# A change to a kernel

A Trainium2 kernel in raw Bass. Each change is traced through the code before it is run; then its result is given, and at the end why.

## The inputs

From the reference program:

~~~python
kernel_name = 'mk_pixart_seq_d2_seqx_r4_7b0447'
~~~

The reference program's inputs, by name, type and shape:

~~~text
x: float32 [8, 112, 256]
ctx_1024: float32 [8, 375, 256]
cond_1024: float32 [8, 256]
L0_xcond_Wq: float32 [256, 256]
L0_xcond_bq: float32 [256]
L0_xcond_Wkv: float32 [256, 512]
L0_xcond_bkv: float32 [512]
L0_xcond_Wp: float32 [256, 256]
L0_xcond_bp: float32 [256]
L0_xcond_Wss_q: float32 [256, 512]
L0_xcond_bss_q: float32 [512]
L0_xcond_Wss_kv: float32 [256, 512]
L0_xcond_bss_kv: float32 [512]
L1_xcond_ada_w: float32 [256, 1536]
L1_xcond_ada_b: float32 [1536]
L1_xcond_qkv_w: float32 [256, 768]
L1_xcond_qkv_b: float32 [768]
L1_xcond_self_o_w: float32 [256, 256]
L1_xcond_self_o_b: float32 [256]
L1_xcond_norm2_g: float32 [256]
L1_xcond_norm2_b: float32 [256]
L1_xcond_q_w: float32 [256, 256]
L1_xcond_q_b: float32 [256]
L1_xcond_kv_w: float32 [256, 512]
L1_xcond_kv_b: float32 [512]
L1_xcond_cross_o_w: float32 [256, 256]
L1_xcond_cross_o_b: float32 [256]
L1_xcond_mlp_w1: float32 [256, 1024]
L1_xcond_mlp_b1: float32 [1024]
L1_xcond_mlp_w2: float32 [1024, 256]
L1_xcond_mlp_b2: float32 [256]
~~~

## The kernel

This version passes the check below. Parts that the changes do not touch are left out, as marked.

~~~python
from contextlib import ExitStack
import numpy as np
import concourse.bass as bass
from concourse import mybir
F32 = mybir.dt.float32
BF16 = mybir.dt.bfloat16
ALU = mybir.AluOpType
ACT = mybir.ActivationFunctionType
AX_X = mybir.AxisListType.X
P = 128
B, T, L, C = 8, 112, 375, 256
H, D = 16, 16
CH = C // P
HC = P // D
# ... lines 15 to 18 left out
SCALE = float(D) ** -0.5
TERMS_K = [0, 1, 0, 1, 2, 0]
TERMS_Q = [0, 0, 1, 1, 0, 2]
NTERM = len(TERMS_K)
WIDE = B * T + P - T
QUAD = 4
DEEP = NTERM * D
# ... lines 26 to 28 left out
def wait(eng, sem, count):
    if isinstance(count, int) and count <= 0:
        return
    eng.wait_ge(sem, count)
def wait_all(eng, pairs):
    for sem, count in pairs:
        eng.wait_ge(sem, count)
class Parts:
    def __init__(self, tensor, vector, scalar, gpsimd, sync, **more):
        self.tensor, self.vector, self.scalar, self.gpsimd, self.sync = tensor, vector, scalar, gpsimd, sync
        self.more = more
class Room:
    def __init__(self, space):
        self.space, self.at = space, 0
# ... lines 43 to 65 left out
def allocate(nc, ctx, dram):
    sh = Shared()
    def sb(name, shape, dt=F32):
        return ctx.enter_context(nc.sbuf_tensor(name, shape, dt))
    sh.dram = dram
    sh.bank = [ctx.enter_context(nc.psum_tensor(f"bank{i}", [P, 512], F32)) for i in range(8)]
    sh.ident = sb("ident", [P, P])
    sh.ident_bf = sb("ident_bf", [P, P], BF16)
    sh.x = sb("x_tokens", [T, B, C])
    sh.ctx = sb("ctx_tokens", [P, B, NT, C])
    sh.ctx_mean = sb("ctx_mean", [P, B, NT])
    sh.ctx_rstd = sb("ctx_rstd", [P, B, NT])
    sh.silu_t = sb("silu_t", [P, CH, B])
    sh.mod = sb("mod", [P, len(MODS), CH, B])
    gates = [sb(f"gate{g}", [P, B * C]) for g in range(2)]
    sh.gate_space = gates
    sh.gate = [g[0:T, :].rearrange("t (b c) -> t b c", c=C) for g in gates]
    sh.wq0 = sb("wq0", [P, CH, C])
    sh.wkv0 = sb("wkv0", [P, CH, 2 * C])
    sh.wo0 = sb("wo0", [P, CH, C])
    sh.wqkv1 = sb("wqkv1", [P, CH, 3 * C])
    sh.wo1 = sb("wo1", [P, CH, C])
    sh.wq2 = sb("wq2", [P, CH, C])
    sh.wkv2 = sb("wkv2", [P, CH, 2 * C])
    sh.wo2 = sb("wo2", [P, CH, C])
    sh.bcol = sb("bias_columns", [P, 8, CH])
    sh.bhid = sb("bias_hidden", [P, HID // P])
    sh.brow = sb("bias_rows", [P, 7, C])
    sh.q_all = sb("q_stack_all", [AUG, H, WIDE], BF16)
    k_space = sb("k_stack_all", [P, H, WIDE], BF16)
    sh.k_all = k_space[0:AUG]
    mod_w = k_space[:, :, :].rearrange("p h n -> p (h n)").bitcast(F32)
    sh.wss = mod_w[:, 0:CH * 4 * C].rearrange("p (k n) -> p k n", k=CH)
    sh.ctx_t = [mod_w[:, i * CH * L:(i + 1) * CH * L].rearrange("p (c n) -> p c n", c=CH) for i in range(4)]
    at = 4 * CH * L
    sh.w1 = mod_w[:, at:at + CH * HID].rearrange("p (k n) -> p k n", k=CH)
    sh.w2 = mod_w[:, at + CH * HID:at + 2 * CH * HID].rearrange("p (k n) -> p k n", n=C)
    sh.wada = mod_w[:, at:at + CH * 6 * C].rearrange("p (k n) -> p k n", k=CH)
    sh.v_space = sb("v_all", [P, B * H * (D + 1)])
    sh.v_all = sh.v_space[0:T, :].rearrange("t (b h e) -> t b h e", b=B, h=H)
    sh.k_space = sb("k_stack", [P, 2 * H * NT * P // 2])
    stack = Room(sh.k_space)
    sh.k_st = [stack.take([AUG, H, NT * P], BF16) for i in range(2)]
    sh.v_sb = [sb(f"v_tokens{i}", [P, NT, H, D + 1]) for i in range(2)]
    return sh
BIAS_COLS = ["bq0", "bk0", "bq1", "bk1", "g2", "b2", "bq2", "bk2"]
BIAS_ROWS = ["bv0", "bp0", "bv1", "bo1", "bv2", "bo2", "bmlp2"]
def load(nc, sh, ctx, sems, ins):
    def sb(name, shape, dt=F32):
        return ctx.enter_context(nc.sbuf_tensor(name, shape, dt))
    cond, e, den, sig, silu = (sb(n, [B, C]) for n in ("cond", "cond_exp", "cond_den", "cond_sig", "cond_silu"))
    stats = sb("ctx_stats", [P, B, NT, 6])
    mv = sb("ctx_mv", [P, B, NT, 2])
    veps = sb("ctx_veps", [P, B, NT])
    half = sb("ctx_half", [P, B, NT])
    bmod = sb("bmod0", [P, 4, CH])
    cond_in, ctx_zero, zeroed, ident_set, half_set = (
        sems.new(n) for n in ("cond_in", "ctx_zero", "zeroed", "ident_set", "half_set"))
    exp_done, silu_step, silu_ready, silu_t_psum, silu_t_ready, mod_psum = (
        sems.new(n) for n in ("exp_done", "silu_step", "silu_ready", "silu_t_psum", "silu_t_ready", "mod_psum"))
    stats_done, aggr_done, veps_done = (sems.new(n) for n in ("stats_done", "aggr_done", "veps_done"))
    sh.mod_in = sems.new("mod_in")
    sh.x_in = sems.new("x_in")
    sh.wq_in = sems.new("wq_in")
    sh.ctx_in = sems.new("ctx_in")
    sh.w_in = sems.new("w_in")
    sh.ada_in = sems.new("ada_in")
    sh.late_in = sems.new("late_in")
    sh.mod_done = sems.new("mod_done")
    sh.ctx_stats_done = sems.new("ctx_stats_done")
    sh.consts_done = sems.new("consts_done")
    def chunks(w):
        return w.rearrange("(k p) n -> p k n", p=P)
    def col(v):
        return v.rearrange("(k p) -> p k", p=P)
    def sync(sp):
        sp.dma_start(cond[:, :], ins["cond_1024"]).then_inc(cond_in, 16)
        sp.dma_start(sh.wss[:, :, 0:2 * C], chunks(ins["L0_xcond_Wss_q"])).then_inc(sh.mod_in, 16)
        sp.dma_start(sh.x[:, 0:QUAD, :], ins["x"][0:QUAD].rearrange("b n c -> n b c")).then_inc(sh.x_in, 16)
        sp.dma_start(sh.x[:, QUAD:B, :], ins["x"][QUAD:B].rearrange("b n c -> n b c")).then_inc(sh.x_in, 16)
        sp.dma_start(sh.wss[:, :, 2 * C:4 * C], chunks(ins["L0_xcond_Wss_kv"])).then_inc(sh.mod_in, 16)
        with nc.allow_non_contiguous_dma(reason="biases, a few KB in all"):
            for m, v in enumerate([ins["L0_xcond_bss_q"][0:C], ins["L0_xcond_bss_q"][C:2 * C],
# ... lines 149 to 157 stand in the diff
            sp.dma_start(sh.ctx[0:rows, :, t, :],
                         ins["ctx_1024"][:, t * P:t * P + rows, :].rearrange("b p c -> p b c")).then_inc(sh.ctx_in, 16)
        sp.dma_start(sh.wkv0[:, :, :], chunks(ins["L0_xcond_Wkv"])).then_inc(sh.w_in, 16)
        sp.dma_start(sh.wo0[:, :, :], chunks(ins["L0_xcond_Wp"])).then_inc(sh.w_in, 16)
        for i, v in enumerate([ins["L0_xcond_bkv"][C:2 * C], ins["L0_xcond_bp"], ins["L1_xcond_qkv_b"][2 * C:3 * C],
                               ins["L1_xcond_self_o_b"], ins["L1_xcond_kv_b"][C:2 * C], ins["L1_xcond_cross_o_b"],
                               ins["L1_xcond_mlp_b2"]]):
            sp.dma_start(sh.brow[:, i, :], v.partition_broadcast(P)).then_inc(sh.w_in, 16)
        with nc.allow_non_contiguous_dma(reason="biases, a few KB in all"):
            for n, v in (("bk0", ins["L0_xcond_bkv"]), ("bk2", ins["L1_xcond_kv_b"])):
                for k in range(CH):
                    sp.dma_start(sh.bcol[:, BIAS_COLS.index(n), k:k + 1],
                                 v[k * P:(k + 1) * P].rearrange("(h d) -> d h", d=D)).then_inc(sh.w_in, 16)
        sp.dma_start(sh.wada, chunks(ins["L1_xcond_ada_w"])).then_inc(sh.ada_in, 16)
        for w, name in ((sh.wqkv1, "L1_xcond_qkv_w"), (sh.wo1, "L1_xcond_self_o_w"),
                        (sh.wq2, "L1_xcond_q_w"), (sh.wkv2, "L1_xcond_kv_w"), (sh.wo2, "L1_xcond_cross_o_w")):
            sp.dma_start(w[:, :, :], chunks(ins[name])).then_inc(sh.late_in, 16)
    def gpsimd(pool):
        pool.memset(sh.ident[:, :], 0.0).then_inc(zeroed, 1)
        pool.memset(sh.ident_bf[:, :], 0.0).then_inc(zeroed, 1)
        pool.wait_ge(zeroed, 2)
        for m in (sh.ident, sh.ident_bf):
            pool.affine_select(out=m[:, :], in_=m[:, :], compare_op=ALU.not_equal, fill=1.0,
                               base=0, pattern=[[-1, P]], channel_multiplier=1).then_inc(ident_set, 1)
        pool.memset(half[:, :, :], -0.5).then_inc(half_set, 1)
    def gpsimd_late(pool):
        for s in range(2):
            pool.memset(sh.v_sb[s][:, :, :, D:D + 1], 1.0).then_inc(sh.consts_done, 1)
        pool.memset(sh.q_all[:, :, B * T:], 0.0).then_inc(sh.consts_done, 1)
        pool.wait_ge(half_set, 1)
        pool.wait_ge(veps_done, 1)
        pool.tensor_tensor(sh.ctx_rstd[:, :, :], veps[:, :, :], half[:, :, :], ALU.pow).then_inc(sh.ctx_stats_done, 1)
    def scalar(act):
        act.wait_ge(cond_in, 16)
# ... lines 192 to 202 left out
    def vector_mod(dve):
        dve.wait_ge(mod_psum, 1)
        mp = sh.bank[7][:, 0:4 * CH * B].rearrange("p (m k b) -> p m k b", k=CH, b=B)
        for m in range(4):
            for k in range(CH):
                dve.tensor_scalar(sh.mod[:, m, k, :], mp[:, m, k, :], bmod[:, m, k:k + 1], MODS[m][1], ALU.add, ALU.add).then_inc(sh.mod_done, 1)
# ... lines 209 to 237 left out
def modulate_second(nc, sh, ctx, sems, ins):
    def sb(name, shape, dt=F32):
        return ctx.enter_context(nc.sbuf_tensor(name, shape, dt))
# ... lines 241 to 246 left out
    ada_b = ins["L1_xcond_ada_b"]
    part_at = [0, C, 3 * C, 4 * C]
    gate_at = [2 * C, 5 * C]
    def sync(sp):
        with nc.allow_non_contiguous_dma(reason="biases, a few KB in all"):
            for m, at in enumerate(part_at):
                sp.dma_start(bmod[:, m, :], ada_b[at:at + C].rearrange("(k p) -> p k", p=P)).then_inc(bias_in, 16)
            for g, at in enumerate(gate_at):
                sp.dma_start(bgate[:, g, :], ada_b[at:at + C].partition_broadcast(B)).then_inc(bias_in, 16)
    def sync_gates(sp):
        sp.wait_ge(gates_ready, 2)
        sp.dma_start(sh.dram["gate"], gates[:, :, :]).then_inc(gate_dram, 16)
# ... lines 259 to 272 left out
                o = (m * CH + k) * B
                for kk in range(CH):
                    last = pe.matmul(sh.bank[6][:, o:o + B], sh.wada[:, kk, part_at[m] + k * P:part_at[m] + (k + 1) * P],
                                     sh.silu_t[:, kk, :], start=kk == 0, stop=kk == CH - 1)
        last.then_inc(mod_psum, 1)
        for g in range(2):
            for kk in range(CH):
                last = pe.matmul(sh.bank[7][0:B, g * C:(g + 1) * C], sh.silu_t[:, kk, :],
                                 sh.wada[:, kk, gate_at[g]:gate_at[g] + C], start=kk == 0, stop=kk == CH - 1)
        last.then_inc(gate_psum, 1)
    return Parts(tensor, vector, None, None, sync, sync_gates=sync_gates, gate_dram=gate_dram,
                 banks_read=[(mod1_done, 4 * CH), (gates_ready, 2)])
def project(nc, sh, ctx, sems, name, eps, scale_of, bias_of, wq, bq, qkv, rooms, tensor_first=(), mod_first=(), bank_first=()):
    N4 = QUAD * T
    QUADS = B // QUAD
    def sb(n, shape, dt=F32):
        return ctx.enter_context(nc.sbuf_tensor(f"{name}_{n}", shape, dt))
    def sem(n):
        return sems.new(f"{name}_{n}")
    stats, mv = sb("stats", [T, B, 6]), sb("mv", [T, B, 2])
    veps, half, rstd = (sb(n, [T, B]) for n in ("veps", "half", "rstd"))
    def place(n, shape, dt=F32):
        room = rooms.get(n.split("_")[-1].rstrip("01"))
        return room.take(shape, dt) if room else sb(n, shape, dt)
    xn = place("xn", [T, B, C])
    xt = [place(f"xt{i}", [P, CH, N4]) for i in range(QUADS)]
    kinds = ["q", "k"] if qkv else ["q"]
    NK = len(kinds)
    full = {k: place(f"{k}_full", [P, CH, N4]) for k in kinds}
    rest = place("rest", [P, CH, N4])
    part = {k: place(f"{k}_part", [P, 3, CH, N4], BF16) for k in kinds}
    qb = sb("qb", [P, CH])
    half_set, qb_set, stats_done, aggr_done, veps_done, rstd_done, xn_done = (
        sem(n) for n in ("half_set", "qb_set", "stats_done", "aggr_done", "veps_done", "rstd_done", "xn_done"))
# ... lines 307 to 313 stand in the diff
        return sh.bank[6 * i + c]
    banks_of = {"q": sh.bank[2:4], "k": sh.bank[4:6]}
    bias_col = {"q": qb, "k": sh.bcol[:, 3, :]}
    terms = {"q": TERMS_Q, "k": TERMS_K}
    def vector_norm(dve, first=()):
        wait_all(dve, first)
        for i in range(QUADS):
            quad = slice(QUAD * i, QUAD * (i + 1))
            for b in range(B)[quad]:
                dve.bn_stats(stats[:, b, :], sh.x[:, b, :]).then_inc(stats_done, 1)
            dve.wait_ge(stats_done, QUAD * (i + 1))
            for b in range(B)[quad]:
                dve.bn_aggr(mv[:, b, :], stats[:, b, :]).then_inc(aggr_done, 1)
            dve.wait_ge(aggr_done, QUAD * (i + 1))
            dve.tensor_scalar(veps[:, quad], mv[:, quad, 1], eps, None, ALU.add).then_inc(veps_done, 1)
        dve.tensor_scalar(qb[:, :], bq, SCALE, None, ALU.mult).then_inc(qb_set, 1)
        for b in range(B):
            if b % QUAD == 0:
                dve.wait_ge(rstd_done, b // QUAD + 1)
            dve.tensor_scalar(xn[:, b, :], sh.x[:, b, :], mv[:, b, 0:1], rstd[:, b:b + 1],
                              ALU.subtract, ALU.mult).then_inc(xn_done, 1)
    def vector_modulate(dve):
        c = CH - 1
        wait_all(dve, mod_first)
        for b in range(B):
            i, j = b // QUAD, b % QUAD
            dve.wait_ge(xt_psum, CH * i + c + 1)
            dve.tensor_scalar(xt[i][:, c, j * T:(j + 1) * T], xt_bank(i, c)[:, j * T:(j + 1) * T], scale_of(c, b), bias_of(c, b),
                              ALU.mult, ALU.add).then_inc(xt_done[c], 1)
    def vector(dve, quads=range(QUADS)):
        for i in quads:
# ... lines 345 to 351 stand in the diff
                dve.wait_ge(split, 4 * at + 2)
                dve.tensor_copy(part[k][:, 1, :, :], rest[:, :, :]).then_inc(split, 1)
                dve.wait_ge(split, 4 * at + 3)
                dve.tensor_tensor(part[k][:, 2, :, :], rest[:, :, :], part[k][:, 1, :, :], ALU.subtract).then_inc(split, 1)
            if qkv:
                for j in range(0, QUAD, 2):
                    n = 2 * i + j // 2
                    dve.wait_ge(v_psum, n + 1)
                    b = QUAD * i + j
                    dve.tensor_tensor(sh.v_all[:, b:b + 2, :, 0:D],
                                      sh.bank[6 + j // 2][0:T, :].rearrange("t (j h d) -> t j h d", j=2, d=D),
                                      sh.brow[0:T, 2:3, :].rearrange("t o (h d) -> t o h d", d=D).broadcast_to([T, 2, H, D]),
                                      ALU.add).then_inc(v_done, 1)
    def gpsimd(pool):
        pool.memset(half[:, :], -0.5).then_inc(half_set, 1)
        pool.wait_ge(half_set, 1)
        for i in range(QUADS):
            quad = slice(QUAD * i, QUAD * (i + 1))
# ... lines 370 to 375 stand in the diff
            act.wait_ge(xt_psum, CH * i + 1)
            for j in range(QUAD):
                b = QUAD * i + j
                act.activation(xt[i][:, 0, j * T:(j + 1) * T], xt_bank(i, 0)[:, j * T:(j + 1) * T], ACT.Identity,
                               bias=bias_of(0, b), scale=scale_of(0, b)).then_inc(xt_done[0], 1)
        for i in range(QUADS):
            for n, k in enumerate(kinds):
                at = NK * i + n
                wait(act, split, 4 * (at - NK + 1))
                for m in range(CH):
                    act.wait_ge(proj_psum, CH * at + m + 1)
                    act.activation(full[k][:, m, :], banks_of[k][m][:, 0:N4], ACT.Identity,
                                   bias=bias_col[k][:, m:m + 1], scale=SCALE if k == "q" else 1.0).then_inc(full_done, 1)
    def tensor(pe):
        for i in range(QUADS):
            pe.wait_ge(xn_done, QUAD * (i + 1))
            if i == 1:
                wait_all(pe, bank_first)
            for c in range(CH):
# ... lines 395 to 401 stand in the diff
            for n, k in enumerate(kinds):
                for m in range(CH):
                    wait(pe, full_done, CH * (NK * (i - 1) + n) + m + 1)
                    for c in range(CH):
                        last = pe.matmul(banks_of[k][m][:, 0:N4], wq[:, c, n * C + m * P:n * C + (m + 1) * P], xt[i][:, c, :],
                                         start=c == 0, stop=c == CH - 1)
                    last.then_inc(proj_psum, 1)
            if qkv:
                if i == 0:
                    for c in range(CH):
                        pe.wait_ge(xt_done[c], QUAD * QUADS)
                for j in range(0, QUAD, 2):
                    wait(pe, v_done, 2 * (i - 1) + j // 2 + 1)
                    for jj in (j, j + 1):
                        for c in range(CH):
                            last = pe.matmul(sh.bank[6 + j // 2][0:T, (jj - j) * C:(jj - j + 1) * C], xt[i][:, c, jj * T:(jj + 1) * T],
                                             wq[:, c, 2 * C:3 * C], start=c == 0, stop=c == CH - 1)
                    last.then_inc(v_psum, 1)
    def sync(sp):
        for i in range(QUADS):
# ... lines 422 to 435 stand in the diff
    keys = KEYS if cross else [T]
    nt = len(keys)
    GH = 4
    NG = H // GH
    NU = NG * nt
    HS = 1 if cross else 4
    NS = H // HS
    LAG = 1 if cross else 2
    S_AT = [0, 3, 6, 8, 11, 14, 16, 16, 16, 16, 16, 16, 16, 16] if cross else [0, 2, 4, 4, 4, 4]
    K0, K1, V0, V1, T0, T1 = range(6)
    FILL_AT = {1: K0, 3: K1, 7: V0, 9: V1, 10: T0, 12: T1} if cross else {}
    MID_AT = {4: 0, 6: 1}
    LOAD_MAX_AT = 8
    MAX_AT = 7 if cross else 3
    TAIL_AT = {1: 0, 3: 1, 5: 2} if cross else {1: 0, 2: 1, 4: 2}
    def sb(n, shape, dt=F32):
        return ctx.enter_context(nc.sbuf_tensor(f"{name}_{n}", shape, dt))
    def sem(n):
        return sems.new(f"{name}_{n}")
    score, score_t, pv, cx, tb = [sh.bank[0], sh.bank[1], sh.bank[7]], [sh.bank[2], sh.bank[3]], sh.bank[4], sh.bank[5], sh.bank[6]
    nm_bank = (tb if cross else cx)[:, CH * T:CH * T + T // 2].bitcast(BF16)
    prob = [sb(f"prob{i}", [P, GH * T]) for i in range(2)]
    nmax, nrest, nparts = sb("nmax", [T, H]), sb("nrest", [T, H]), sb("nparts", [T, P // H, H], BF16)
    nm_t = [sb(f"nm_t{i}", [3 * H, T], BF16) for i in range(2)]
    pv_sb = sb("pv_sb", [P, NG * T])
    rden = sb("rden", [T, H])
    on = sb("on", [T, C])
    ot = sb("ot", [P, CH, T])
    if gate is not None:
        gated, bog = sb("gated", [T, C]), sb("bog", [T, C])
    if cross:
        xn = sb("xn", [P, NT, C])
        ct, kf, kr = sh.ctx_t[0:2], sh.ctx_t[2], sh.ctx_t[3]
        kp = [sb("kp", [P, 3, CH, L], BF16), Room(sh.v_space).take([P, 3, CH, L], BF16)]
    xn_done, fill_psum, fill_read, rest_done, mid_done = (
        sem(n) for n in ("xn_done", "fill_psum", "fill_read", "rest_done", "mid_done"))
    split = [sem(f"split{c}") for c in range(CH)]
    stacked = [[sem(f"stacked{s}{c}") for c in range(CH)] for s in range(2)]
    v_done, w_copied, w_ordered = sem("v_done"), sem("w_copied"), sem("w_ordered")
    v_loaded = [sem(f"v_loaded{s}") for s in range(2)]
    s_psum, max_done, nm_step, nm_psum, nm_done = (sem(n) for n in ("s_psum", "max_done", "nm_step", "nm_psum", "nm_done"))
    nparts_set, pad_set, ones_set = sem("nparts_set"), sem("pad_set"), sem("ones_set")
    nm_in = [sem(f"nm_in{s}") for s in range(2)]
    st_psum, exp_done, pv_psum, pv_read = (sem(n) for n in ("st_psum", "exp_done", "pv_psum", "pv_read"))
    tail1, rden_done, on_done, tail2, ot_done, tail3, tb_free, base_done, bog_done, gated_done = (
        sem(n) for n in ("tail1", "rden_done", "on_done", "tail2", "ot_done", "tail3", "tb_free", "base_done", "bog_done", "gated_done"))
    def has_fill(slot, k):
        b = slot + (2 if k in (K0, K1) else 1 if k in (V0, V1) else 3)
        return not isinstance(slot, int) or 0 <= b < B
    def fill_no(slot, k):
        if isinstance(slot, int):
            return sum(has_fill(s, j) for s in range(-3, slot) for j in range(6)) + sum(has_fill(slot, j) for j in range(k))
        return 6 * slot + 12 + k
    def pe_fill(pe, slot, k, par):
        wait(pe, fill_read, fill_no(slot, k))
        if k in (K0, K1):
            m = k - K0
            for c in range(CH):
                last = pe.matmul(cx[:, 0:L], wkv[:, c, m * P:(m + 1) * P], ct[par][:, c, :], start=c == 0, stop=c == CH - 1)
        elif k in (V0, V1):
            for t in ((0, 1) if k == V0 else (2,)):
                rows = keys[t]
                for c in range(CH):
                    last = pe.matmul(cx[0:rows, (t % 2) * C:(t % 2 + 1) * C], ct[1 - par][:, c, t * P:t * P + rows], wkv[:, c, C:2 * C],
                                     start=c == 0, stop=c == CH - 1)
        else:
            c = k - T0
            if c == 0:
                wait(pe, xn_done, NT * (slot + 4))
            for t, rows in enumerate(keys):
                last = pe.transpose(cx[:, t * P:t * P + rows], xn[0:rows, t, c * P:(c + 1) * P], sh.ident[0:rows, 0:rows])
        last.then_inc(fill_psum, 1)
    def pe_scores(pe, b, par, lo, hi, cnt):
        for i in range(lo, hi):
            if i == 0 and isinstance(b, int) and b == 0:
                pe.wait_ge(stacks.more["stacked"][0], stacks.more["stacked_count"])
            if cross and i == 0:
                pe.wait_ge(stacked[par][0], cnt * 16 * NTERM)
            if cross and i * HS == HC:
                pe.wait_ge(stacked[par][1], cnt * 16 * NTERM)
            wait(pe, max_done, NS * b + (i - 2 if i else 0))
            for h in range(i * HS, (i + 1) * HS):
                o = (h - i * HS) * T
                w = L if cross else T
                keys_h = sh.k_st[par][0:DEEP, h, 0:w] if cross else sh.k_all[0:DEEP, h, bass.ds(b * T, T)]
                last = pe.matmul(score[i % 3][:, o:o + w], sh.q_all[0:DEEP, h, bass.ds(b * T, P)], keys_h, start=True, stop=True)
            last.then_inc(s_psum, 1)
    def pe_max_t(pe, b):
        pe.wait_ge(nm_step, 4 * b + 4)
        wait(pe, nm_done, b)
        pe.transpose(nm_bank, nparts[:, :, :].rearrange("t a h -> t (a h)"),
                     sh.ident_bf[0:T, 0:T]).then_inc(nm_psum, 1)
    def pe_scores_t(pe, b, par, u, cnt):
        g, t = u // nt, u % nt
        if u == 0:
            pe.wait_ge(nm_in[par], 16 * cnt)
        wait(pe, exp_done, NU * b + u - 1)
        for j in range(GH):
            h = g * GH + j
            keys_h = sh.k_st[par][0:AUG, h, t * P:(t + 1) * P] if cross else sh.k_all[0:AUG, h, bass.ds(b * T, P)]
            last = pe.matmul(score_t[u % 2][:, j * T:(j + 1) * T], keys_h, sh.q_all[0:AUG, h, bass.ds(b * T, T)],
                             start=True, stop=True)
        last.then_inc(st_psum, 1)
    def pe_values(pe, b, par, u, cnt):
        g, t = u // nt, u % nt
        if u == 0:
            wait(pe, pv_read, b)
            if cross:
                pe.wait_ge(v_done, NT * (b + 1))
            else:
                pe.wait_ge(v_loaded[par], 16 * cnt)
        pe.wait_ge(exp_done, NU * b + u + 1)
        rows = keys[t]
        for j in range(GH):
            h = g * GH + j
            last = pe.matmul(pv[32 * j:32 * j + D + 1, g * T:(g + 1) * T], sh.v_sb[par][0:rows, t, h, :],
# ... lines 552 to 586 left out
    def act_slot(act, b, par, cnt, has_e, has_s, has_tail):
        for u in range(NU + 1):
            if has_e and u < NU:
                rows = keys[u % nt]
                act.wait_ge(st_psum, NU * b + u + 1)
                wait(act, pv_psum, NU * b + u - 1)
# ... lines 593 to 595 left out
            if has_tail and TAIL_AT.get(u) == 1:
                act.wait_ge(tail2, b)
                act.activation(ot[:, :, :], tb[:, 0:CH * T].rearrange("p (c n) -> p c n", c=CH), ACT.Copy).then_inc(ot_done, 1)
            if FILL_AT.get(u) in (K0, K1) and has_fill(b, K0):
# ... lines 600 to 602 left out
                wait(act, stacked[par][m], 16 * NTERM * cnt[0])
                act.activation(kp[par][:, 0, m, :], cx[:, 0:L], ACT.Identity, bias=bk[:, m:m + 1]).then_inc(fill_read, 1)
            if cross and u in MID_AT and has_fill(b, K0):
                m = MID_AT[u]
                act.wait_ge(rest_done, CH * (b + 2) + m + 1)
                act.activation(kp[par][:, 1, m, :], kr[:, m, :], ACT.Copy).then_inc(mid_done, 1)
            if FILL_AT.get(u) in (V0, V1) and has_fill(b, V0):
                k = FILL_AT[u]
                act.wait_ge(fill_psum, fill_no(b, k) + 1)
                wait(act, pv_psum, NU * b)
                for t in ((0, 1) if k == V0 else (2,)):
                    rows = keys[t]
                    last = act.activation(sh.v_sb[1 - par][0:rows, t, :, 0:D],
                                          cx[0:rows, (t % 2) * C:(t % 2 + 1) * C].rearrange("p (h d) -> p h d", d=D), ACT.Copy)
                last.then_inc(fill_read, 1)
            if FILL_AT.get(u) in (T0, T1) and has_fill(b, T0):
# ... lines 619 to 623 left out
                else:
                    act.activation(ct[1 - par][:, c, :], cx[:, 0:L], ACT.Copy).then_inc(fill_read, 1)
        if has_e:
            act.wait_ge(pv_psum, NU * b + NU)
            wait(act, tail1, b)
            act.activation(pv_sb[:, :], pv[:, 0:NG * T], ACT.Copy).then_inc(pv_read, 1)
    def dve_norm_context(dve, b):
        if not isinstance(b, int) or b > 0:
            dve.wait_ge(fill_psum, fill_no(b - 4, T1) + 1)
        for t in range(NT):
            x_in = sh.ctx[:, bass.ds(b, 1), t, :]
            if ln:
                dve.tensor_scalar(xn[:, t, :], x_in, sh.ctx_mean[:, bass.ds(b, 1), t], sh.ctx_rstd[:, bass.ds(b, 1), t],
                                  ALU.subtract, ALU.mult).then_inc(xn_done, 1)
            else:
                dve.tensor_copy(xn[:, t, :], x_in).then_inc(xn_done, 1)
    def dve_slot(dve, b, par, cnt, has_s, has_tail, norm_next):
        for u in range(NU + 1):
            if has_tail and TAIL_AT.get(u) == 0:
                dve.wait_ge(tail1, b)
                tp = tb[0:T, :].rearrange("t (h e) -> t h e", e=32)
                dve.reciprocal(rden[:, :], tp[:, :, D]).then_inc(rden_done, 1)
                dve.wait_ge(rden_done, b)
                dve.tensor_tensor(on[:, :].rearrange("t (h d) -> t h d", d=D), tp[:, :, 0:D],
                                  rden[:, :].rearrange("t (h o) -> t h o", o=1).broadcast_to([T, H, D]), ALU.mult).then_inc(on_done, 1)
# ... lines 649 to 659 left out
            if has_s:
                n = b + LAG
                for i in range(S_AT[u], S_AT[u + 1]):
                    dve.wait_ge(s_psum, NS * n + i + 1)
                    if i == 0:
                        wait(dve, nm_step, 4 * n)
# ... lines 666 to 668 left out
            if has_s and u == MAX_AT:
                dve.wait_ge(max_done, NS * (n + 1))
                wait(dve, nm_psum, n)
# ... lines 672 to 679 left out
                wait(dve, nm_in[(par + LAG) % 2], 16 * (cnt[1] - 1))
# ... lines 681 to 683 left out
    def pool_slot(pool, b, par, has_e):
        if has_e:
# ... lines 686 to 688 left out
            else:
                wait(pool, base_done, b)
# ... lines 691 to 701 left out
        if cross and has_fill(b, V0):
            for t, k in enumerate((V0, V0, V1)):
                if t != 1:
                    pool.wait_ge(fill_read, fill_no(b, k) + 1)
                v = sh.v_sb[1 - par][0:keys[t], t, :, 0:D]
                pool.tensor_tensor(v, v, sh.brow[0:keys[t], bv_row, :].rearrange("p (h d) -> p h d", d=D), ALU.add).then_inc(v_done, 1)
    def sp_load_half(sp, b, par, c):
        wait(sp, st_psum, NU * (b - 2) + (NU // 2) * (c + 1))
        sp.wait_ge(split[c], 3 * (b + 1))
        for s, w in enumerate(TERMS_K):
            sp.dma_start(sh.k_st[par][s * D:(s + 1) * D, c * HC:(c + 1) * HC, 0:L], kp[par][:, w, c, :]).then_inc(stacked[par][c], 16)
# ... lines 713 to 715 left out
    def sp_load_values(sp, b, par):
        wait(sp, pv_psum, NU * (b - 1))
# ... lines 718 to 733 left out
    def run_main(eng, slot, before_loop=()):
        run(slot, range(-1 if cross else -2, 1))
        wait_all(eng, before_loop)
        with eng.Fori(0, 2) as i:
            slot(2 * i + 1, 1, (i + 1, i + 2))
            slot(2 * i + 2, 0, (i + 2, i + 1 + LAG))
        run(slot, range(5, B + 1))
    def on_tensor(pe):
        return lambda b, par, cnt: pe_slot(pe, b, par, cnt, within(b, 0), within(b, LAG), within(b, -1))
# ... lines 743 to 749 left out
        return lambda b, par, cnt: sp_slot(sp, b, par, within(b, LAG), within(b, 2))
    def tensor_ahead(pe):
        wait_all(pe, ahead["tensor"])
        pe.wait_ge(w_ordered, CH)
        run(on_tensor(pe), AHEAD)
    def scalar_ahead(act):
        wait_all(act, ahead["scalar"])
        run(on_scalar(act), AHEAD)
    def vector_ahead(dve):
        wait_all(dve, ahead["vector"])
        w_heads = kr[:, :, 0:C]
        dve.tensor_copy(w_heads, wkv[:, :, 0:C]).then_inc(w_copied, 1)
        dve.wait_ge(w_copied, 1)
        for c in range(CH):
            dve.tensor_copy(wkv[:, c, 0:C].rearrange("p (m d h) -> p m d h", m=CH, h=HC),
                            w_heads[:, c, :].rearrange("p (m h d) -> p m d h", m=CH, d=D)).then_inc(w_ordered, 1)
        run(on_vector(dve), AHEAD)
    def gpsimd_pads(pool):
        for s in range(2):
            pool.memset(sh.k_st[s][:, :, L:], 0.0).then_inc(pad_set, 1)
        pool.wait_ge(pad_set, 2)
    def gpsimd_ones(pool, behind=None):
        if behind is not None:
            pool.wait_ge(split[behind], 3)
        for s in range(2):
            pool.memset(sh.k_st[s][DEEP:AUG, :, :], 1.0).then_inc(ones_set, 1)
        pool.wait_ge(ones_set, 2)
    def gpsimd_ahead(pool):
        run(on_gpsimd(pool), AHEAD)
    def sync_ahead(sp):
        sp.wait_ge(pad_set, 2)
        run(on_sync(sp), AHEAD)
    def tensor(pe):
        wait_all(pe, first["tensor"])
        pe.wait_ge(nparts_set, 1)
        if cross:
            pe.wait_ge(ones_set, 2)
        run_main(pe, on_tensor(pe), [(stacks.more["stacked"][1], stacks.more["stacked_count"])])
    def scalar(act):
        run_main(act, on_scalar(act))
    def vector(dve):
        dve.memset(nparts[:, 3:5, :], 0.0).then_inc(nparts_set, 1)
        dve.memset(nparts[:, 5:, :], 0.0).then_inc(tb_free, 1)
        run_main(dve, on_vector(dve))
    def gpsimd(pool):
        wait_all(pool, first["gpsimd"])
        run_main(pool, on_gpsimd(pool))
    def sync(sp):
        wait_all(sp, first["sync"])
        run_main(sp, on_sync(sp))
    return Parts(tensor, vector, scalar, gpsimd, sync, tensor_ahead=tensor_ahead, vector_ahead=vector_ahead,
                 scalar_ahead=scalar_ahead, gpsimd_ahead=gpsimd_ahead, sync_ahead=sync_ahead,
                 gpsimd_pads=gpsimd_pads, gpsimd_ones=gpsimd_ones)
def phase_mlp(nc, sh, out):
    N2 = 2 * T
    NH = HID // P
    with ExitStack() as ctx:
        semaphores = ctx.enter_context(Semaphores(nc))
        def sb(n, shape, dt=F32):
            return ctx.enter_context(nc.sbuf_tensor(f"mlp_{n}", shape, dt))
        def sem(n):
            return semaphores.new(f"mlp_{n}")
        w1, w2 = sh.w1, sh.w2
        stats, mv, veps, half, rstd, pause = sb("stats", [T, 2, 6]), sb("mv", [T, 2, 2]), sb("veps", [T, 2]), sb("half", [T, 2]), sb("rstd", [T, 2]), sb("pause", [T, 1])
        xn = sb("xn", [T, 2, C])
        xt = sb("xt", [P, CH, N2])
        hid = sb("hid", [P, NH, N2])
        y, yg, yo = sb("y", [T, 2, C]), sb("yg", [T, 2, C]), sb("yo", [T, 2, C])
        half_set, stats_done, aggr_done, veps_done, rstd_done, xn_done = (
            sem(n) for n in ("half_set", "stats_done", "aggr_done", "veps_done", "rstd_done", "xn_done"))
        xt_psum, xt_done, h_psum, hid_done, y_psum, y_step, stored = (
            sem(n) for n in ("xt_psum", "xt_done", "h_psum", "hid_done", "y_psum", "y_step", "stored"))
        xt_bank, y_bank = sh.bank[0], sh.bank[5:7]
        def norm(dve, p):
            for j in range(2):
# ... lines 825 to 832 left out
            wait(dve, xt_psum, p)
# ... lines 834 to 843 left out
        def finish(dve, p):
            for j in range(2):
# ... lines 846 to 852 left out
                if j == 0:
                    wait(dve, stored, 32 * p)
                dve.tensor_tensor(yo[:, j, :], yg[:, j, :], sh.x[:, b, :].rearrange("t o c -> t (o c)"), ALU.add).then_inc(y_step, 1)
        def transposes(pe, p):
            pe.wait_ge(xn_done, 2 * p + 2)
            wait(pe, xt_done, 4 * p)
# ... lines 859 to 863 left out
        def first_matmuls(pe, p):
            pe.wait_ge(xt_done, 4 * p + 4)
            for m in range(NH):
                wait(pe, hid_done, NH * p + m - 3)
# ... lines 868 to 871 left out
        def second_matmuls(pe, p):
            wait(pe, y_step, 6 * p - 2)
# ... lines 874 to 880 left out
        with nc.Block() as block:
# ... lines 882 to 904 left out
                    modulate(dve, p + 1)
                    finish(dve, p)
                finish(dve, PAIRS - 1)
            @block.scalar
            def _(act):
                def hidden(p):
                    for m in range(NH):
                        act.wait_ge(h_psum, NH * p + m + 1)
                        if m == 0:
                            wait(act, y_psum, 2 * p)
                        act.activation(hid[:, m, :], sh.bank[1 + m % 4][:, 0:N2], ACT.Gelu_apprx_tanh,
                                       bias=sh.bhid[:, m:m + 1]).then_inc(hid_done, 1)
                hidden(0)
                with act.Fori(1, PAIRS) as p:
                    hidden(p)
            @block.tensor
            def _(pe):
                transposes(pe, 0)
                first_matmuls(pe, 0)
                transposes(pe, 1)
                second_matmuls(pe, 0)
                with pe.Fori(1, PAIRS - 1) as p:
                    first_matmuls(pe, p)
                    transposes(pe, p + 1)
                    second_matmuls(pe, p)
                first_matmuls(pe, PAIRS - 1)
                second_matmuls(pe, PAIRS - 1)
def modulation(sh, m):
    return lambda c, b: sh.mod[:, m, c, b:b + 1]
def first_layer(nc, sh, ins):
    with ExitStack() as ctx:
        sems = ctx.enter_context(Semaphores(nc))
        ld = load(nc, sh, ctx, sems, ins)
        md = modulate_second(nc, sh, ctx, sems, ins)
# ... lines 939 to 945 stand in the diff
            "gpsimd": pj.more["x_read"], "sync": []}, {
            "tensor": [(sh.w_in, w_all), (sh.mod_done, NM)], "scalar": [(sh.mod_done, NM), (sh.w_in, w_all)],
            "vector": [(sh.ctx_stats_done, 2), (sh.w_in, w_all)]})
        block = ctx.enter_context(nc.Block())
        @block.sync
        def _(sp):
            ld.sync(sp)
            md.sync(sp)
            pj.sync(sp)
            at.more["sync_ahead"](sp)
            md.more["sync_gates"](sp)
            at.sync(sp)
            sp.wait_ge(md.more["gate_dram"], 16)
            sp.wait_ge(sh.late_in, 16 * 5)
        @block.gpsimd
        def _(pool):
            ld.gpsimd(pool)
            at.more["gpsimd_pads"](pool)
            at.more["gpsimd_ones"](pool)
            pj.gpsimd(pool)
            ld.more["gpsimd_late"](pool)
            at.more["gpsimd_ahead"](pool)
            at.gpsimd(pool)
        @block.scalar
        def _(act):
            ld.scalar(act)
            pj.scalar(act)
            at.more["scalar_ahead"](act)
            at.scalar(act)
# ... lines 975 to 981 stand in the diff
            pj.vector(dve, [0])
            at.more["vector_ahead"](dve)
            pj.vector(dve, [1])
            md.vector(dve)
            at.vector(dve)
        @block.tensor
        def _(pe):
            ld.tensor(pe)
            pj.tensor(pe)
            md.tensor(pe)
            at.more["tensor_ahead"](pe)
            at.tensor(pe)
def self_attention(nc, sh):
    with ExitStack() as ctx:
        sems = ctx.enter_context(Semaphores(nc))
        gate_in = sems.new("gate_in")
        stack = Room(sh.k_space)
        pj = project(nc, sh, ctx, sems, "p1", 1e-6, modulation(sh, 5), modulation(sh, 4), sh.wqkv1, sh.bcol[:, 2, :], True,
                     {n: stack for n in ("full", "rest", "part")})
        pad_set = sems.new("pad_set")
        at = attend(nc, sh, ctx, sems, "a1", False, False, None, None, 2, sh.wo1, 3, 0, pj, {
            "tensor": pj.more["banks_read"], "gpsimd": pj.more["x_read"] + [(gate_in, 32)],
            "sync": pj.more["banks_read"] + [(pad_set, 3)]})
        block = ctx.enter_context(nc.Block())
        @block.sync
        def _(sp):
            for g in range(2):
                sp.dma_start(sh.gate[g], sh.dram["gate"][:, g, :].partition_broadcast(T)).then_inc(gate_in, 16)
            pj.sync(sp)
            at.sync(sp)
        @block.gpsimd
        def _(pool):
            pj.gpsimd(pool)
            pool.memset(sh.k_all[:, :, B * T:], 0.0).then_inc(pad_set, 1)
            pool.memset(sh.v_all[:, :, :, D:D + 1], 1.0).then_inc(pad_set, 1)
# ... lines 1017 to 1021 left out
        def _(act):
            pj.scalar(act)
            at.scalar(act)
        @block.vector
        def _(dve):
            pj.more["vector_norm"](dve)
            pj.more["vector_modulate"](dve)
            pj.vector(dve)
            at.vector(dve)
        @block.tensor
        def _(pe):
            pj.tensor(pe)
            pe.wait_ge(pad_set, 3)
            at.tensor(pe)
def cross_attention(nc, sh, ins):
    with ExitStack() as ctx:
        sems = ctx.enter_context(Semaphores(nc))
        mlp_in = sems.new("mlp_in")
        pj = project(nc, sh, ctx, sems, "p2", 1e-6, lambda c, b: sh.bcol[:, 4, c:c + 1], lambda c, b: sh.bcol[:, 5, c:c + 1],
                     sh.wq2, sh.bcol[:, 6, :], False, {"xn": Room(sh.v_space), "xt": Room(sh.gate_space[0])})
        at = attend(nc, sh, ctx, sems, "a2", True, False, sh.wkv2, sh.bcol[:, 7, :], 4, sh.wo2, 5, None, pj, {
            "tensor": pj.more["banks_read"], "gpsimd": pj.more["x_read"], "sync": []}, {"tensor": [], "scalar": [], "vector": []})
        block = ctx.enter_context(nc.Block())
        @block.sync
        def _(sp):
            sp.dma_start(sh.w1, ins["L1_xcond_mlp_w1"].rearrange("(k p) n -> p k n", p=P)).then_inc(mlp_in, 16)
            sp.dma_start(sh.w2, ins["L1_xcond_mlp_w2"].rearrange("(k p) n -> p k n", p=P)).then_inc(mlp_in, 16)
            at.more["sync_ahead"](sp)
            pj.sync(sp)
            at.sync(sp)
            sp.wait_ge(mlp_in, 32)
        @block.gpsimd
        def _(pool):
            at.more["gpsimd_pads"](pool)
            pj.gpsimd(pool)
            at.more["gpsimd_ahead"](pool)
            at.more["gpsimd_ones"](pool, behind=CH - 1)
            at.gpsimd(pool)
        @block.scalar
        def _(act):
            at.more["scalar_ahead"](act)
            pj.scalar(act)
            at.scalar(act)
        @block.vector
        def _(dve):
            at.more["vector_ahead"](dve)
            pj.more["vector_norm"](dve)
            pj.more["vector_modulate"](dve)
            pj.vector(dve)
            at.vector(dve)
        @block.tensor
        def _(pe):
            at.more["tensor_ahead"](pe)
            pj.tensor(pe)
# ... lines 1076 to 1083 stand in the diff
        sh = allocate(nc, ctx, dram)
        first_layer(nc, sh, ins)
        self_attention(nc, sh)
        cross_attention(nc, sh, ins)
        phase_mlp(nc, sh, out)
_OUT = ((B, T, C), "float32")
def kernel(**inputs):
    import numpy as _np
    import concourse.bacc as _bacc
    from concourse import mybir as _mybir
    from concourse.bass_utils import run_bass_kernel_spmd as _run
    nc = _bacc.Bacc("TRN2", target_bir_lowering=False, num_devices=1)
    arrays, ins = {}, {}
    for name, value in inputs.items():
        a = _np.ascontiguousarray(value)
        arrays[f"in_{name}_dram"] = a
        ins[name] = nc.dram_tensor(f"in_{name}_dram", a.shape, _mybir.dt.from_np(a.dtype), kind="ExternalInput").ap()
    out = nc.dram_tensor("out_0_dram", _OUT[0], _mybir.dt.from_np(_np.dtype(_OUT[1])), kind="ExternalOutput").ap()
    build(nc, ins, out)
    r = _run(nc, [arrays], core_ids=[0])
    return r.results[0]["out_0_dram"]
~~~

## The check

Each version is built for the chip and then run in the instruction-level simulator with its race detector on. The run must end, and the outputs must be finite and agree with the reference within bounds. A version can fail by a data race, a semaphore race, a deadlock, NaN or inf, wrong values, a read of memory that it has not written, or a refusal by the build. The simulator fills memory that was never written with NaN and refuses most reads of bytes that still belong to an earlier tile.

## Change 1, to the kernel above

~~~diff
--- before.py
+++ after.py
@@ -149,9 +149,13 @@
                                    ins["L0_xcond_bss_kv"][0:C], ins["L0_xcond_bss_kv"][C:2 * C]]):
                 sp.dma_start(bmod[:, m, :], col(v)).then_inc(sh.mod_in, 16)
             sp.dma_start(sh.wq0[:, :, :], chunks(ins["L0_xcond_Wq"])).then_inc(sh.wq_in, 16)
+            for n, v in (("g2", ins["L1_xcond_norm2_g"]), ("b2", ins["L1_xcond_norm2_b"])):
+                sp.dma_start(sh.bcol[:, BIAS_COLS.index(n), :], col(v)).then_inc(sh.wq_in, 16)
             for n, v in (("bq0", ins["L0_xcond_bq"]), ("bq1", ins["L1_xcond_qkv_b"][0:C]), ("bk1", ins["L1_xcond_qkv_b"][C:2 * C]),
-                         ("g2", ins["L1_xcond_norm2_g"]), ("b2", ins["L1_xcond_norm2_b"]), ("bq2", ins["L1_xcond_q_b"])):
-                sp.dma_start(sh.bcol[:, BIAS_COLS.index(n), :], col(v)).then_inc(sh.wq_in, 16)
+                         ("bq2", ins["L1_xcond_q_b"])):
+                for k in range(CH):
+                    sp.dma_start(sh.bcol[:, BIAS_COLS.index(n), k:k + 1],
+                                 v[k * P:(k + 1) * P].rearrange("(h d) -> d h", d=D)).then_inc(sh.wq_in, 16)
             sp.dma_start(sh.bhid[:, :], col(ins["L1_xcond_mlp_b1"])).then_inc(sh.wq_in, 16)
         sp.wait_ge(ctx_zero, 1)
         for t, rows in enumerate(KEYS):
@@ -307,7 +311,7 @@
     xt_done = [sem(f"xt_done{c}") for c in range(CH)]
     xt_psum, proj_psum, v_psum, full_done, v_done, split = (
         sem(n) for n in ("xt_psum", "proj_psum", "v_psum", "full_done", "v_done", "split"))
-    written = sem("written")
+    w_copied, w_ordered = sem("w_copied"), sem("w_ordered")
     stacked = [sem(f"stacked{i}") for i in range(QUADS)]
     all_of = {"q": sh.q_all, "k": sh.k_all}
     def xt_bank(i, c):
@@ -345,7 +349,8 @@
             for n, k in enumerate(kinds):
                 at = NK * i + n
                 dve.wait_ge(full_done, CH * (at + 1))
-                wait(dve, written, 16 * (at - NK + 1))
+                if i > 0:
+                    dve.wait_ge(stacked[i - 1], 16 * CH * NTERM * (n + 1))
                 dve.tensor_copy(part[k][:, 0, :, :], full[k][:, :, :]).then_inc(split, 1)
                 dve.wait_ge(split, 4 * at + 1)
                 dve.tensor_tensor(rest[:, :, :], full[k][:, :, :], part[k][:, 0, :, :], ALU.subtract).then_inc(split, 1)
@@ -370,6 +375,14 @@
             pool.wait_ge(veps_done, i + 1)
             pool.tensor_tensor(rstd[:, quad], veps[:, quad], half[:, quad], ALU.pow).then_inc(rstd_done, 1)
     def scalar(act):
+        wait_all(act, tensor_first)
+        for n in range(NK):
+            act.activation(rest[:, :, 0:C], wq[:, :, n * C:(n + 1) * C], ACT.Copy).then_inc(w_copied, 1)
+            act.wait_ge(w_copied, n + 1)
+            for c in range(CH):
+                act.activation(wq[:, c, n * C:(n + 1) * C].rearrange("p (m d h) -> p m d h", m=CH, h=HC),
+                               rest[:, c, 0:C].rearrange("p (m h d) -> p m d h", m=CH, d=D), ACT.Copy).then_inc(w_ordered, 1)
+            act.wait_ge(w_ordered, CH * (n + 1))
         act.wait_ge(qb_set, 1)
         wait_all(act, mod_first)
         for i in range(QUADS):
@@ -395,7 +408,7 @@
                 for j in range(QUAD):
                     last = pe.transpose(xt_bank(i, c)[:, j * T:(j + 1) * T], xn[:, QUAD * i + j, c * P:(c + 1) * P], sh.ident[0:T, 0:T])
                 last.then_inc(xt_psum, 1)
-        wait_all(pe, tensor_first)
+        pe.wait_ge(w_ordered, CH * NK)
         for i in range(QUADS):
             for c in range(CH):
                 pe.wait_ge(xt_done[c], QUAD * (i + 1))
@@ -422,14 +435,12 @@
             for n, k in enumerate(kinds):
                 at = NK * i + n
                 sp.wait_ge(split, 4 * (at + 1))
-                d = sh.dram[f"{k}_parts"]
-                sp.dma_start(d[i].rearrange("t c p n -> p t c n"), part[k][:, :, :, :]).then_inc(written, 16)
-                sp.wait_ge(written, 16 * (at + 1))
-                for t, w in enumerate(terms[k]):
-                    sp.dma_start(all_of[k][t * D:(t + 1) * D, :, i * N4:(i + 1) * N4],
-                                 d[i, w].rearrange("c (h d) n -> d (c h) n", d=D)).then_inc(stacked[i], 16)
+                for c in range(CH):
+                    for t, w in enumerate(terms[k]):
+                        sp.dma_start(all_of[k][t * D:(t + 1) * D, c * HC:(c + 1) * HC, i * N4:(i + 1) * N4],
+                                     part[k][:, w, c, :]).then_inc(stacked[i], 16)
     return Parts(tensor, vector, scalar, gpsimd, sync, vector_norm=vector_norm, vector_modulate=vector_modulate,
-                 stacked=stacked, stacked_count=16 * NTERM * NK,
+                 stacked=stacked, stacked_count=16 * CH * NTERM * NK,
                  banks_read=[(full_done, CH * NK * QUADS)] + ([(v_done, 2 * QUADS)] if qkv else []),
                  x_read=[(xn_done, B)])
 def attend(nc, sh, ctx, sems, name, cross, ln, wkv, bk, bv_row, wo, bo_row, gate, stacks, first, ahead=None):
@@ -939,7 +950,7 @@
         NM = 4 * CH
         pj = project(nc, sh, ctx, sems, "p0", 1e-5, modulation(sh, 0), modulation(sh, 1), sh.wq0, sh.bcol[:, 0, :], False,
                      {"xn": Room(sh.v_space), "xt": Room(sh.gate_space[0]), "full": Room(sh.gate_space[1]), "rest": Room(sh.gate_space[1][:, 1024:])},
-                     tensor_first=[(sh.wq_in, 16 * 8)], mod_first=[(sh.mod_done, NM)], bank_first=[(sh.mod_done, NM)])
+                     tensor_first=[(sh.wq_in, 16 * 12)], mod_first=[(sh.mod_done, NM)], bank_first=[(sh.mod_done, NM)])
         w_all = 16 * 13
         at = attend(nc, sh, ctx, sems, "a0", True, True, sh.wkv0, sh.bcol[:, 1, :], 0, sh.wo0, 1, None, pj, {
             "tensor": pj.more["banks_read"] + md.more["banks_read"] + [(sh.consts_done, 4)],
@@ -975,7 +986,7 @@
         @block.vector
         def _(dve):
             ld.vector(dve)
-            pj.more["vector_norm"](dve, [(sh.wq_in, 16 * 8), (sh.x_in, 32)])
+            pj.more["vector_norm"](dve, [(sh.wq_in, 16 * 12), (sh.x_in, 32)])
             ld.more["vector_mod"](dve)
             pj.more["vector_modulate"](dve)
             ld.more["vector_late"](dve)
@@ -1076,8 +1087,6 @@
             at.tensor(pe)
 def build(nc, ins, out):
     dram = {
-        "q_parts": nc.dram_tensor("q_parts", (B // QUAD, 3, CH, P, QUAD * T), BF16, kind="Internal").ap(),
-        "k_parts": nc.dram_tensor("k_parts", (B // QUAD, 3, CH, P, QUAD * T), BF16, kind="Internal").ap(),
         "gate": nc.dram_tensor("gate_rows", (B, 2, C), F32, kind="Internal").ap(),
     }
     with ExitStack() as ctx:
~~~

### Trace

1. Diff inventory.
 - Load: `g2`, `b2` keep `col(v)`; `bq0`, `bq1`, `bk1`, `bq2` now load per `k` in a (d h) order. All raise `wq_in`.
 - Project names: `written` goes; `w_copied`, `w_ordered` come.
 - DVE split: the wait on `written` becomes a wait on `stacked[i - 1]`, only for i > 0.
 - ACT: a prologue reorders the columns of `wq` through `rest`.
 - PE: `tensor_first` becomes `w_ordered >= CH * NK`.
 - SP: the DRAM trip goes; direct SBUF DMAs from `part` to `q_all`/`k_all` come, and `stacked_count` doubles.
 - First layer: two `wq_in` targets become 16 * 12. Build: the DRAM parts go.

2. Count on `wq_in`. Is 12 right? `wq0` gives 1, `g2` and `b2` give 2, four biases times CH = 2 give 8, and `bhid` gives 1. The sum is 12, so 192, which matches both waits. Each waits for the whole total, so no mixture of DMAs can meet it early.

3. Layout. HC = 128 // 16 = 8. A bias source `"(h d) -> d h"` is [16, 8], and its destination is [128, 1], so partition p = 8d + h. The weight write views columns as `"p (m d h) -> p m d h"` and reads `"p (m h d) -> p m d h"`, so output column 8d + h in block m holds old column 16h + d. A projection therefore puts head h, element d on partition 8d + h, the bias order. The DMA destination is [16, 8, 448], d outer and h inner, and the source `part[k][:, w, c, :]` is [128, 448]. Both have 57344 elements in the same order. Head 8 holds h = 0 of c = 1, and `c * HC` = 8 agrees. The source takes its partitions from dim 0, and the destination's later dims stay within its row. `g2` and `b2` act on input channels, which are not permuted. V columns 2C:3C are untouched, so the value heads keep their order.

4. ACT prologue in p0. ACT waits for `wq_in` 192 before reading `wq0`. The copy fills `rest[:, :, 0:C]`, 256 of 448 columns. `w_copied` 1 is awaited before the rewrite of `wq`, and each of the two c writes raises `w_ordered`, reaching 2. PE waits for CH * NK = 2. In p1, NK = 2: n = 0 ends with `w_ordered` 2, then `rest` is overwritten, `w_copied` reaches 2, and `w_ordered` reaches 4. PE waits for 4. The wait before the second `rest` write covers the first reads of it.

5. Can DVE write `rest` while ACT still uses it? DVE's first split needs `full_done`, which needs `proj_psum`, whose matmuls follow the `w_ordered` wait. That closes it in all three phases. `rest` in p0 occupies words 1024 to 1919 of `gate_space[1]`, past `full`, which takes 896. In p1 the Room holds 1792 + 896 + 2688 = 5376 words of 6144. Operands are fp32 in SBUF with three free dims at most, which ACT can address. `wqkv1` and `wq2` are complete through `late_in` 80 before the first block ends.

6. Deadlock. ACT waits on DMAs that SP issues before its `ctx_zero` wait. DVE's i = 1 split waits on DMAs that follow i = 0 splits, and SP needs only `split` there. No cycle appears in the printed lines.

7. Final count of `stacked[i]`. Each kind issues CH * NTERM = 12 DMAs, adding 192. p0 and p2 total 192; p1 totals 384. `stacked_count` = 16 * 2 * 6 * NK gives those values. Consumers wait for the full totals.

8. Removed `written` block. Formerly SP waited for each `written` value before the next kind, so those counts arrived one DMA at a time. The new reuse wait is `dve.wait_ge(stacked[i - 1], 16 * CH * NTERM * (n + 1))`. In p0 and p2, i = 1, n = 0 waits for 192, the whole total of `stacked[0]`. That closes for NK = 1.

9. The same wait in p1, by hand. kinds = ["q", "k"].
 - i = 0, q: DVE brings `split` to 4; SP issues 12 DMAs out of `part["q"]` on `stacked[0]`.
 - i = 0, k: DVE brings `split` to 8; SP waits only `split >= 8` and issues 12 DMAs out of `part["k"]`, also on `stacked[0]`.
 - i = 1, q: DVE waits `full_done` 6, then `stacked[0] >= 192`, and overwrites `part["q"][:, 0, :, :]`.
 Does anything hold back the k DMAs until the q DMAs complete? Between the two groups SP has no wait on `stacked[0]`. DVE's k split at i = 0 has no wait on it either, since `if i > 0` skips it. So 24 DMAs, total 384, can be in flight on one semaphore.

10. Does the SP queue order them? The Trainium skill's DMA page says completion is not FIFO per issuing engine, and that two in-flight DMAs sharing a semaphore let a wait pass on the later one's increments. Here 192 may be reached by, for example, all the increments of 11 q DMAs, part of the twelfth's and some of a k DMA's, with one q DMA still reading `part["q"]`. The `full_done` wait does not help: it depends on proj matmuls and ACT. ACT's `split` wait, `4 * (at - NK + 1)`, is 4 at at = 1 + NK - 2 = 1 and 4 for at = 2 as well once recomputed: 4 * (2 - 2 + 1) = 4. It covers splits only and never DMA completion.

11. The step above miscounts one case: at = 1 gives 4 * 0 = 0, so no wait; at = 2 gives 4. The conclusion is unchanged. The i = 1, n = 1 wait is 384, the full total, and is sound.

12. Weighing. Layout, counts, the `rest` scratch and the weight order close. The one open place is the p1 wait for 192 on `stacked[0]`, halfway through 24 unordered DMAs. Different increments can meet it, whatever the actual timing. A data race on `part["q"]` follows from the same place, but the ambiguous wait comes first. The forecast is a semaphore race in self-attention's projection.

Verdict before the run: it fails with a semaphore race (chance of passing: 12 in 100).

### Result

The version failed with a semaphore race.

~~~text
SemaphoreRace: DVE (I-3991) waits for semaphore $118 p1_stacked0 >= 192, which can be met by SP (I-3547) (incremented it to 16), SP (I-3548) (incremented it to 32), SP (I-3549) (incremented it to 48), SP (I-3550) (incremented it to 64), SP (I-3551) (incremented it to 80), SP (I-3552) (incremented it to 96), SP (I-3553) (incremented it to 112), SP (I-3554) (incremented it to 128), SP (I-3555) (incremented it to 144), SP (I-3556) (incremented it to 160), SP (I-3557) (incremented it to 176), SP (I-3558) (incremented it to 192) and also by SP (I-3551) (incremented it to 80), SP (I-3552) (incremented it to 96), SP (I-3553) (incremented it to 112), SP (I-3554) (incremented it to 128), SP (I-3555) (incremented it to 144), SP (I-3556) (incremented it to 160), SP (I-3557) (incremented it to 176), SP (I-3558) (incremented it to 192), SP (I-3560) (incremented it to 208), SP (I-3561) (incremented it
~~~

## Trying a fix

Steps 9 and 10 found it. I-3991 is DVE's n = 0 wait for 192 on `p1_stacked0`. I-3547 to I-3558 are the twelve q DMAs; the second set skips I-3547 to I-3550 and takes k DMAs from I-3560 before the message is cut.

~~~diff
--- before.py
+++ after.py
@@ -436,4 +436,5 @@
                 at = NK * i + n
                 sp.wait_ge(split, 4 * (at + 1))
+                wait(sp, stacked[i], 16 * CH * NTERM * n)
                 for c in range(CH):
                     for t, w in enumerate(terms[k]):
~~~

SP now issues the k DMAs only after all twelve q DMAs brought `stacked[i]` to 192, so the k increments are ordered after those that DVE counts. At n = 0 `wait` adds nothing, so p0 and p2 are unchanged, and the totals 192 and 384 stay. The q DMAs depend on nothing behind the new wait, so no cycle forms. The remaining risk is a second fault in the column reorder or the direct DMAs. Chance of passing: 88 in 100.

The patched version passed the check.

The run confirms that the added SP wait removes the race on `stacked[0]` and the check found no second fault behind it; the patched version was not run on a chip. The patch cures the fault but adds more order than needed. At each i in p1, the k DMAs can no longer overlap the q DMAs, though they read another `part` tile and write another stack. A semaphore for each kind would keep that overlap.

## Why change 1 failed

The deciding rule is in the Trainium skill's DMA page: completion is not FIFO per issuing engine, and in-flight DMAs sharing a semaphore can let a wait pass early. The passing kernel was protected by `sp.wait_ge(written, 16 * (at + 1))`, which let each DMA on `written` complete before the next was issued. A chip could be harmed: `tensor_copy(part[k][:, 0, :, :], ...)` may overwrite data that a late q DMA still reads (not run).

The trace in hindsight. Step 9 decided it, with step 10 supplying the DMA rule. Step 10 also gives the ACT wait at at = 1 as 4, where `4 * (at - NK + 1)` is 0; step 11 corrects it, and the conclusion stands. The result settles that the p1 wait for 192 is ambiguous. The data race on `part["q"]` named in step 12 has the same cause; the patched version lacks it, since its wait needs all 12 q DMAs. No deciding step rested on left-out lines.

To carry over. When a change lets several DMA groups count on one semaphore, check every wait below the final total: unless the other group's increments are ordered after that wait, or after the increments that the wait counts, the partial count does not show which group has landed.
